# A change to a kernel

A Trainium2 kernel in Tile. Each change is traced through the code before it is run; then its result is given, and at the end why.

## The inputs

The reference program's inputs, by name, type and shape:

~~~text
L0_attn_x_seq: float32 [4, 1024, 128]
L0_attn_Wq: float32 [128, 128]
L0_attn_bq: float32 [128]
L0_attn_Wk: float32 [128, 128]
L0_attn_bk: float32 [128]
L0_attn_Wv: float32 [128, 128]
L0_attn_bv: float32 [128]
L0_attn_gamma: float32 []
L0_ffn_w_router: float32 [8, 128]
L0_ffn_w1: float32 [8, 128, 176]
L0_ffn_w2: float32 [8, 176, 128]
L0_ffn_w3: float32 [8, 128, 176]
L0_c: float32 [4, 128]
L0_wmod: float32 [128, 768]
L1_attn_Wq: float32 [4, 128, 128]
L1_attn_bq: float32 [4, 128]
L1_attn_Wk: float32 [4, 128, 128]
L1_attn_bk: float32 [4, 128]
L1_attn_Wv: float32 [4, 128, 128]
L1_attn_bv: float32 [4, 128]
L1_attn_Wo: float32 [4, 128, 128]
L1_attn_bo: float32 [4, 128]
L1_attn_W1: float32 [4, 128, 512]
L1_attn_b1: float32 [4, 512]
L1_attn_W2: float32 [4, 512, 128]
L1_attn_b2: float32 [4, 128]
L1_attn_g1: float32 [4, 128]
L1_attn_be1: float32 [4, 128]
L1_attn_g2: float32 [4, 128]
L1_attn_be2: float32 [4, 128]
L1_attn_gf: float32 [128]
L1_attn_bef: float32 [128]
L1_ffn_Wr: float32 [128, 8]
L1_ffn_br: float32 [8]
L1_ffn_W1: float32 [8, 128, 256]
L1_ffn_b1: float32 [8, 256]
L1_ffn_W2: float32 [8, 256, 128]
L1_ffn_b2: float32 [8, 128]
L1_c: float32 [4, 128]
L1_wmod: float32 [128, 768]
L2_attn_W_write: float32 [128, 128]
L2_attn_W_read: float32 [128, 128]
L2_attn_W_beta: float32 [1, 128]
L2_attn_decay: float32 [1]
L2_ffn_Wr: float32 [128, 8]
L2_ffn_br: float32 [8]
L2_ffn_W1: float32 [8, 128, 512]
L2_ffn_b1: float32 [8, 512]
L2_ffn_W2: float32 [8, 512, 128]
L2_ffn_b2: float32 [8, 128]
L2_c: float32 [4, 128]
L2_wmod: float32 [128, 768]
L3_attn_Wq: float32 [128, 128]
L3_attn_bq: float32 [128]
L3_attn_Wk: float32 [128, 128]
L3_attn_bk: float32 [128]
L3_attn_Wv: float32 [128, 128]
L3_attn_bv: float32 [128]
L3_attn_Wa: float32 [1, 128]
L3_attn_ba: float32 [1]
L3_attn_Wb: float32 [1, 128]
L3_attn_bb: float32 [1]
L3_attn_Wg: float32 [128, 128]
L3_attn_bg: float32 [128]
L3_attn_Wo: float32 [128, 128]
L3_attn_bo: float32 [128]
L3_ffn_Wp1: float32 [128, 128]
L3_ffn_bp1: float32 [128]
L3_ffn_Wp2: float32 [128, 8]
L3_ffn_bp2: float32 [8]
L3_ffn_W1: float32 [8, 128, 256]
L3_ffn_b1: float32 [8, 256]
L3_ffn_W2: float32 [8, 256, 128]
L3_ffn_b2: float32 [8, 128]
L3_ffn_Wo: float32 [128, 128]
L3_ffn_bo: float32 [128]
L3_c: float32 [4, 128]
L3_wmod: float32 [128, 768]
~~~

## The kernel

This version passes the check below. Parts that the changes do not touch are left out, as marked.

~~~python
from contextlib import ExitStack
import numpy as np
import concourse.bass as bass
import concourse.tile as tile
from concourse import mybir
from concourse._compat import with_exitstack
F32 = mybir.dt.float32
I32 = mybir.dt.int32
AF = mybir.ActivationFunctionType
ALU = mybir.AluOpType
AX = mybir.AxisListType
P = 128
B = 4
T = 1024
NS = T // P
NT = B * T
NC = NT // 512
NTL = NT // P
E = 8
L0H = 176
L0J = E * L0H // P
# ... lines 22 to 27 stand in the diff
    for name, width in spec:
        at[name] = (n, n + width)
        n += width
    return at, n
_CONST, _CONST_N = _layout(
    [("ident", P), ("rank8", E), ("iota8", E), ("pidx", 1), ("p1", 1), ("n128", 1),
     ("mu", P), ("hm", 4), ("hsel", 16), ("bm", P), ("e_ji", P), ("e_ij", P), ("row1", P), ("lvl", 7 * P)]
)
_COLS_SPEC = [(f"c{i}", B) for i in range(4)] + [("l0_bq", 1), ("l0_bk", 1)]
for _i in range(L1L):
    _COLS_SPEC += [(f"l1_{n}{_i}", 1) for n in ("bq", "bk", "bo", "b2", "g1", "be1", "g2", "be2")]
    _COLS_SPEC += [(f"l1_b1{_i}", 4)]
_COLS_SPEC += [("l1_gf", 1), ("l1_bef", 1), ("l1f_b1", 2 * E)]
_COLS_SPEC += [(f"l3_{n}", 1) for n in ("bq", "bk", "bg", "bo", "fbp1", "fbo")]
_COLS, _COLS_N = _layout(_COLS_SPEC)
_ROWS, _ROWS_N = _layout(
    [("l0_gamma", 1), ("l0_bk", P), ("l0_bv", P), ("l1_bv", L1L * P), ("l1f_br", E), ("l2_decay", 1),
     ("l2f_br", E), ("l3_bv", P), ("l3_bab", 2), ("l3f_bp2", E)]
)
_W0, _W0_N = _layout(
    [("wq", P), ("wk", P), ("wkv", 2 * P), ("wr", E), ("w1", E * L0H), ("w3", E * L0H), ("w2", L0J * P),
     ("sel", E * L0H)]
)
_W1, _W1_N = _layout(
    [("wq", L1L * P), ("wk", L1L * P), ("wv", L1L * P), ("wo", L1L * P), ("w1", L1L * 4 * P),
     ("w2", L1L * 4 * P), ("wr", E), ("fw1", E * 2 * P), ("fw2", E * 2 * P), ("fb2", P)]
)
_W2, _W2_N = _layout([("wwrite", P), ("wbeta", 1), ("wread", P), ("wr", E)])
_W3, _W3_N = _layout(
    [("wq", P), ("wk", P), ("wv", P), ("wab", 2), ("wg", P), ("wo", P), ("wp1", P), ("wp2", E), ("fwo", P)]
)
G2_N = 512 + 512 + 4 + 1
G3_N = 256 + 256 + 2 + 1
def _constants():
    i = np.arange(P)
    out = np.zeros((P, _CONST_N), np.float32)
    def put(name, a):
        lo, hi = _CONST[name]
        out[:, lo:hi] = np.asarray(a, np.float32).reshape(P, hi - lo)
    row, col = i[:, None], i[None, :]
    put("ident", row == col)
    put("mu", row <= col)
    lvl = []
    for k in range(7):
        s = 1 << k
        lvl.append((row // (2 * s) == col // (2 * s)) & ((row // s) % 2 == 1) & ((col // s) % 2 == 0))
    put("lvl", np.stack(lvl, 1))
    put("e_ji", np.maximum(col - row, 0))
    put("e_ij", np.maximum(row - col, 0))
    put("row1", np.broadcast_to(col + 1, (P, P)))
    put("n128", np.full(P, P))
    put("p1", i + 1)
    put("pidx", i)
    put("iota8", np.broadcast_to(np.arange(E), (P, E)))
# ... lines 82 to 89 left out
class Flow:
# ... lines 91 to 94 left out
    def __init__(self):
        self.clock = dict.fromkeys(("PE", "DVE", "ACT", "POOL", "SP"), 0.0)
        self.free, self.marks, self.table = {}, {}, None
# ... lines 98 to 103 left out
    def mark(self, key, later=0.0):
        self.marks[key] = self.at + later
    def _start(self, chain):
# ... lines 107 to 116 left out
        if what == "wait":
            return max(chain["t"], self.marks[arg]) if arg in self.marks else None
# ... lines 119 to 123 left out
    def run(self, chains):
        live = [{"gen": g, "t": 0.0, "want": None, "rank": 0.0, "no": i} for i, g in enumerate(chains)]
        while live:
# ... lines 127 to 137 left out
            first = min(s for s, _ in ready)
            at, c = next((s, c) for s, c in ready if s <= first + self.SLACK)
# ... lines 140 to 168 left out
def run(table=None, **engines):
    return ("run", (table, engines))
# ... lines 171 to 175 left out
def rank(r):
    return ("rank", r)
def spawn(chain):
    return ("spawn", chain)
def wait(key):
    return ("wait", key)
# ... lines 182 to 193 left out
def adaln_stack_kernel(ctx: ExitStack, tc: tile.TileContext, a):
# ... lines 195 to 198 left out
    lnp = ctx.enter_context(tc.tile_pool(name="norm", bufs=2))
# ... lines 200 to 238 left out
    first = _CONST["rank8"][0], _ROWS["l1_bv"][0]
    nc.scalar.dma_start(cols, a["cols"])
    nc.sync.dma_start(cst[:, : first[0]], a["consts"][:, : first[0]])
    nc.scalar.dma_start(rows[:, : first[1]], a["rows"][: first[1]].partition_broadcast(P))
# ... lines 243 to 262 left out
    x4, h4 = steps(x), steps(h)
    def chunk(t, c):
        return t[:, c * 512 : (c + 1) * 512]
    def load_x(lo, hi):
        nc.sync.dma_start(x4[:, :, lo:hi, :], steps(a["x"])[:, :, lo:hi, :])
# ... lines 268 to 286 left out
    mods = [cp.tile([P, 6, B], F32, name=f"mod{i}") for i in range(4)]
# ... lines 288 to 306 left out
    with tc.tile_pool(name="modp", bufs=1) as mp:
# ... lines 308 to 310 left out
        nc.scalar.dma_start(cst[:, first[0] :], a["consts"][:, first[0] :])
# ... lines 312 to 315 left out
        nc.scalar.dma_start(rows[:, first[1] :], a["rows"][first[1] :].partition_broadcast(P))
# ... lines 317 to 330 left out
    def layernorm(src, dst, affine):
# ... lines 332 to 345 left out
        if len(affine) == 1:
            S.activation(dst, v4(xn), AF.Identity, scale=affine[0][0], bias=affine[0][1])
        else:
            for t in range(4):
                S.activation(
                    dst[:, t, :], xn[:, t * P : (t + 1) * P], AF.Identity, scale=affine[t][0], bias=affine[t][1]
                )
    def mod_col(i, k, b):
        return mods[i][:, k, b : b + 1]
    def ln_step(i, n):
        layernorm(x4[:, :, n, :], h4[:, :, n, :], [(mod_col(i, 1, b), mod_col(i, 0, b)) for b in range(B)])
    def ln_chunk(i, c):
        b = c // 2
        layernorm(v4(chunk(x, c)), v4(chunk(h, c)), [(mod_col(i, 4, b), mod_col(i, 3, b))])
    def add_gated_step(i, n, val):
        for b in range(B):
            V.scalar_tensor_tensor(x4[:, b, n, :], val[:, b, :], mod_col(i, 2, b), x4[:, b, n, :], ALU.mult, ALU.add)
    def add_gated_chunk(i, c, val):
        V.scalar_tensor_tensor(chunk(x, c), val, mod_col(i, 5, c // 2), chunk(x, c), ALU.mult, ALU.add)
# ... lines 365 to 371 left out
    def stock(fl, kind, n, shape=(P, B, P), dt=F32):
# ... lines 373 to 379 left out
    def norm(fl, src, dst, affine):
        xb = yield from one("xt")
        pb = yield from one("ps")
        p = v4(pb.t)
        yield run(PE=4 * TR_LEN)
        for t in range(4):
            PE.transpose(p[:, t, :], src[:, t, :], ident)
        xt = xb.t
        yield run(ACT=COPY_LEN)
        S.copy(xt, p)
        fl.give(pb)
        st, mv = (yield from one("st")), (yield from one("mv"))
        ve, rs = (yield from one("ve")), (yield from one("rs"))
        yield run(DVE=1.74)
        for t in range(4):
            V.bn_stats(st.t[:, t, :], xt[:, t, :])
        for t in range(4):
            V.bn_aggr(mv.t[:, t, :], st.t[:, t, :])
        yield run(POOL=1.3)
        G.tensor_scalar(ve.t, mv.t[:, :, 1], 1e-5, None, ALU.add)
        G.tensor_tensor(rs.t, ve.t, mhalf, ALU.pow)
        yield run(DVE=4 * STT_LEN)
        for t in range(4):
            V.tensor_scalar(
                xt[:, t, :], xt[:, t, :], mv.t[:, t, 0:1], rs.t[:, t : t + 1], ALU.subtract, ALU.mult
            )
        fl.give(st, mv, ve, rs)
        pb = yield from one("ps")
        p = v4(pb.t)
        yield run(PE=4 * TR_LEN)
        for t in range(4):
            PE.transpose(p[:, t, :], xt[:, t, :], ident)
        fl.give(xb)
        if len(affine) == 1:
            yield run(ACT=0.78)
            S.activation(dst, p, AF.Identity, scale=affine[0][0], bias=affine[0][1])
        else:
            yield run(ACT=2.28)
            for t in range(4):
                S.activation(dst[:, t, :], p[:, t, :], AF.Identity, scale=affine[t][0], bias=affine[t][1])
        fl.give(pb)
# ... lines 421 to 427 left out
    def route_stock(fl, n_gd=3, n_gt=2):
# ... lines 429 to 438 left out
    def route(fl, n, wr, bias):
# ... lines 440 to 444 left out
        yield run(PE=0.8)
        for b in range(B):
            mm(lg[:, b, :], h4[:, b, n, :], wr)
        yield run(DVE=0.5)
# ... lines 449 to 479 left out
        yield run(PE=4 * TR_LEN)
# ... lines 481 to 483 left out
        yield run(ACT=COPY_LEN)
        S.copy(flat(gt.t)[:E, :], pb.t[:E, :])
        fl.give(pb)
        yield run(SP=0.2)
        nc.sync.dma_start(gd.t, flat(gt.t)[:E, :])
        fl.mark(("gates", n), 2.5)
        return gt, gd
    def l0():
        pw_rows = [once(f"pw{i}", (P, P // 2 + P)) for i in range(2)]
        g2, grow = small("pw_g", (P, 8)), once("pw_row", (P, P))
        dec, g128 = pw_rows[1][:, P // 2 :], g2[:, 7:8]
        dw = dec[:, P - 1 : P]
        fl = flow()
        psum = banks()
        fl.stock("ps", psum[:7])
        fl.stock("po", psum[7:])
        norm_stock(fl, 3)
        route_stock(fl)
        fl.stock("o", [v4(norm_tile(tag)) for tag in ("ln_xc", "ln_sq", "ln_xn")])
        for kind, n in (("q", 2), ("k", 1), ("kd", 2), ("at", 2), ("qs", 2)):
            stock(fl, kind, n)
        stock(fl, "va", 2, (P, B, P + 1))
        stock(fl, "s", 2, (P, B, P + 1))
        stock(fl, "rd", 2, (P, 2))
        stock(fl, "fu", 4, (P, 512))
        stock(fl, "gate", 12, (P, 512))
        stock(fl, "wm", 1, (P, 6 * P))
        for b in fl.free["va"]:
            G.memset(b.t[:, :, P : P + 1], 1.0)
        ready, states, routed, gates, pos = {}, {-1: None}, {}, {}, {}
        def powers():
            half_p = P // 2
            yield rank(-1.5)
            V.tensor_copy(g2[:, 0:1], R("l0_gamma"))
            yield run(DVE=7 * 0.1)
            for k in range(1, 8):
                V.tensor_tensor(g2[:, k : k + 1], g2[:, k - 1 : k], g2[:, k - 1 : k], ALU.mult)
            for t in pw_rows:
                G.memset(t[:, :half_p], 0.0)
            G.tensor_copy(pw_rows[0][:, half_p:], ident)
            for k in range(7):
                src, dst, s = pw_rows[k % 2], pw_rows[1 - k % 2], 1 << k
                yield run(DVE=0.35)
                V.scalar_tensor_tensor(
                    dst[:, half_p:], src[:, half_p - s : half_p - s + P], g2[:, k : k + 1], src[:, half_p:],
                    ALU.mult, ALU.add,
                )
            fl.mark("dec")
            V.tensor_copy(grow[:, 0:1], g2[:, 0:1])
            for k in range(7):
                s = 1 << k
                yield run(DVE=0.16)
                V.tensor_scalar(grow[:, s : 2 * s], grow[:, :s], g2[:, k : k + 1], None, ALU.mult)
            fl.mark("grow")
# ... lines 538 to 545 stand in the diff
                nc.sync.dma_start(wm.t, a[f"wmod{i}"])
                fl.mark(("wm", i), 12.0)
                yield wait(("wm", i))
# ... lines 549 to 554 stand in the diff
                yield rank(n - 2)
                yield from norm(fl, x4[:, :, n, :], h4[:, :, n, :], affine(0))
                yield from prep_step(n)
        def prep_step(n):
            hn = h4[:, :, n, :]
            qb, kb = (yield from one("q")), (yield from one("k"))
            for o, nm in ((qb, "q"), (kb, "k")):
                pb = yield from one("ps")
                yield run(PE=mm_len(512))
                mm(v4(pb.t), W(0, "w" + nm), hn)
                yield run(ACT=act_len(512))
                S.activation(o.t, v4(pb.t), AF.Relu, bias=C("l0_b" + nm))
                fl.give(pb)
            yield wait("dec")
            va, kd = (yield from one("va")), (yield from one("kd"))
            pv, pk = yield take("ps", 2)
            yield run(PE=4 * mm_len(P) + 4 * TR_LEN)
            for b in range(B):
                mm(v4(pv.t)[:, b, :], h4[:, b, n, :], W(0, "wkv", 1))
            for b in range(B):
                PE.transpose(v4(pk.t)[:, b, :], kb.t[:, b, :], ident)
            yield run(DVE=dve_len(512), ACT=act_len(512))
            V.tensor_tensor(va.t[:, :, :P], v4(pv.t), rep(R("l0_bv"), B), ALU.add)
            S.activation(kd.t, v4(pk.t), AF.Copy, scale=dw)
            fl.give(pv, pk)
            at = yield from one("at")
            pb = yield from one("ps")
            yield run(PE=4 * mm_len(P))
            for b in range(B):
                mm(v4(pb.t)[:, b, :], kb.t[:, b, :], qb.t[:, b, :])
            yield run(DVE=dve_len(512))
            V.tensor_tensor(at.t, v4(pb.t), rep(dec, B), ALU.mult)
            fl.give(pb, kb)
            qs = None
            if n:
                yield wait("grow")
                qs = yield from one("qs")
                yield run(POOL=pool_len(512))
                G.tensor_tensor(qs.t, qb.t, rep(grow, B), ALU.mult)
            fl.give(qb)
            ready[n] = va, kd, at, qs
            fl.mark(("prep", n))
        def halves_of(pbs):
            return [pb.t[:, : 2 * (P + 1)].rearrange("p (a b) -> p a b", a=2) for pb in pbs]
        def state():
            for n in range(NS - 1):
                yield rank(n - 2)
                yield wait(("prep", n))
                va, kd, _, _ = ready[n]
                s = yield from one("s")
                pbs = yield take("ps", 2)
                yield run(PE=4 * mm_len(P + 1))
                for b in range(B):
                    mm(halves_of(pbs)[b // 2][:, b % 2, :], kd.t[:, b, :], va.t[:, b, :])
                yield run(DVE=2 * dve_len(2 * P + 2))
                for i, p in enumerate(halves_of(pbs)):
                    b2 = slice(2 * i, 2 * i + 2)
                    if n:
                        V.scalar_tensor_tensor(s.t[:, b2, :], states[n - 1].t[:, b2, :], g128, p, ALU.mult, ALU.add)
                    else:
                        V.tensor_copy(s.t[:, b2, :], p)
                fl.give(*pbs)
                states[n] = s
                fl.mark(("s", n))
        def attn():
            for n in range(NS):
                yield rank(n - 1)
                yield wait(("prep", n))
                va, kd, at, qs = ready.pop(n)
                if n:
                    yield wait(("s", n - 1))
                s = states[n - 1]
                o = yield from one("o")
                pbs = yield take("ps", 2)
                yield run(PE=(1.79 if n else 0.9))
                for b in range(B):
                    p = halves_of(pbs)[b // 2][:, b % 2, :]
                    mm(p, at.t[:, b, :], va.t[:, b, :], True, n == 0)
                    if n:
                        mm(p, qs.t[:, b, :], s.t[:, b, :], False, True)
                rds = yield take("rd", 2)
                yield run(DVE=0.7)
                for rd, p in zip(rds, halves_of(pbs)):
                    V.tensor_scalar(rd.t, p[:, :, P], 1e-6, None, ALU.add)
                    V.reciprocal(rd.t, rd.t)
                yield run(ACT=4 * 0.39)
                for b in range(B):
                    p = halves_of(pbs)[b // 2][:, b % 2, :P]
                    S.activation(o.t[:, b, :], p, AF.Copy, scale=rds[b // 2].t[:, b % 2 : b % 2 + 1])
                fl.give(*pbs, *rds, at)
                if n:
                    fl.give(qs)
                if n < NS - 1:
                    yield wait(("s", n))
                fl.give(va, kd)
                if n:
                    fl.give(s)
                pb = yield from one("ps")
                yield run(PE=4 * TR_LEN)
                for b in range(B):
                    PE.transpose(v4(pb.t)[:, b, :], o.t[:, b, :], ident)
                fl.give(o)
                yield run(DVE=4 * STT_LEN)
                add_gated_step(0, n, v4(pb.t))
                fl.give(pb)
                fl.mark(("x", n))
        def router():
            for n in range(NS):
                yield rank(n)
                yield wait(("x", n))
                yield from norm(fl, x4[:, :, n, :], h4[:, :, n, :], affine(3))
                gt, gd = yield from route(fl, n, W(0, "wr"), None)
                fl.give(gt)
                routed[n] = gd
                fl.mark(("routed", n))
        def gate_loads():
            for n in range(NS):
                yield rank(n)
                yield wait(("gates", n))
                yield wait(("routed", n))
                gd = routed.pop(n)
                for j in range(L0J):
                    g = yield from one("gate")
                    lo = j * P
                    cuts = [lo] + [e * L0H for e in range(E + 1) if lo < e * L0H < lo + P] + [lo + P]
                    yield run(SP=0.2 * len(cuts))
                    for c0, c1 in zip(cuts, cuts[1:]):
                        e = c0 // L0H
                        nc.sync.dma_start(g.t[c0 - lo : c1 - lo, :], gd.t[e, :].partition_broadcast(c1 - c0))
                    gates[n, j] = g
                    fl.mark(("gate", n, j), 3.0)
                fl.give(gd)
        def experts(w, ways):
            for i in range(w, NS * L0J, ways):
                n, j = divmod(i, L0J)
                yield rank(n + 4 + j / L0J)
                yield wait(("gate", n, j))
                hn = h4[:, :, n, :]
                u = yield from one("fu")
                pa, pb = yield take("ps", 2)
                yield run(PE=2 * mm_len(512))
                mm(v4(pa.t), W(0, "w1", j), hn)
                mm(v4(pb.t), W(0, "w3", j), hn)
                yield run("silu", ACT=act_len(512))
                S.activation(u.t, pa.t, AF.Silu)
                yield run(DVE=dve_len(512))
                V.tensor_tensor(u.t, u.t, pb.t, ALU.mult)
                fl.give(pa, pb)
                g = gates.pop((n, j))
                yield run(POOL=pool_len(512))
                G.tensor_tensor(u.t, u.t, g.t, ALU.mult)
                fl.give(g)
                if n not in pos:
                    pos[n] = None
                    pos[n] = [(yield from one("po")), 0]
                    fl.mark(("po", n))
                yield wait(("po", n))
                yield run(PE=mm_len(512))
                po, k = pos[n]
                mm(po.t, W(0, "w2", j), u.t, k == 0, k == L0J - 1)
                pos[n][1] += 1
                fl.give(u)
                if k == L0J - 1:
                    yield run(DVE=4 * STT_LEN)
                    for b in range(B):
                        V.scalar_tensor_tensor(
# ... lines 721 to 728 stand in the diff
                        ("y1", 2), ("fu", 5)):
            stock(fl, kind, n)
        stock(fl, "fe", 1, (P, 2, B, P))
        stock(fl, "a3", 2, (P, 3, B, P))
        three = new(wide, [P, 3 * 512], "three", bufs=1)
        fl.stock("ps", [ps() for _ in range(3)])
        fl.stock("acc", [acc()])
        fl.stock("sp", [[three[:, 512 * i : 512 * i + 512] for i in range(3)] + [acc()]])
        norm_stock(fl, 3)
        fl.stock("az", [v4(norm_tile(tag)) for tag in ("ln_xc", "ln_sq", "ln_xn")])
        stock(fl, "qx", 2, (P, 4, B, P))
        stock(fl, "vz", 2, (P, B, 544))
        stock(fl, "ard", 2, (P, B, 16))
        for b in fl.free["vz"]:
            G.memset(b.t, 0.0)
# ... lines 744 to 750 stand in the diff
        def prep(which):
            for l in range(L1L):
                for n in range(which, NS, 2):
                    yield rank(l * NS + n + ahead)
                    yield wait(("y", l, n))
                    yield from prep_step(l, n)
        def prep_step(l, n):
            yn = y4[:, :, n, :]
            qb, kb = (yield from one("aq")), (yield from one("ak"))
            eb = yield from one("fe")
            es = [eb.t[:, i] for i in range(2)]
            for e, o, nm in zip(es, (qb, kb), "qk"):
                pb = yield from one("ps")
                yield run(PE=mm_len(512))
                mm(v4(pb.t), W(1, "w" + nm, l), yn)
                yield run(DVE=dve_len(512), ACT=act_len(512))
                V.tensor_scalar(flat(e), pb.t, C(f"l1_b{nm}{l}"), 0.0, ALU.add, ALU.min)
                S.activation(flat(o.t), pb.t, AF.Relu, bias=C(f"l1_b{nm}{l}"))
                fl.give(pb)
            vb = yield from one("av")
            vp = yield from one("ps")
            yield run(PE=4 * mm_len(P))
            for b in range(B):
                mm(v4(vp.t)[:, b, :], y4[:, b, n, :], W(1, "wv", l))
            yield run("exp", ACT=1.1)
            both = eb.t.rearrange("p i b t -> p (i b t)")
            S.activation(both, both, AF.Exp)
            yield run(POOL=2 * pool_len(512))
            for e, o in zip(es, (qb, kb)):
                G.tensor_tensor(o.t, o.t, e, ALU.add)
            fl.give(eb)
            q, k = qb.t, kb.t
            lo = _ROWS["l1_bv"][0] + l * P
            yield run(DVE=dve_len(512))
            V.tensor_tensor(vb.t, v4(vp.t), rep(rows[:, lo : lo + P], B), ALU.add)
            fl.give(vp)
            kt = yield from one("akt")
            kp = yield from one("ps")
            yield run(PE=4 * TR_LEN)
            for b in range(B):
                PE.transpose(v4(kp.t)[:, b, :], k[:, b, :], ident)
            yield run(ACT=COPY_LEN)
            S.copy(kt.t, v4(kp.t))
            fl.give(kp)
            if n or l:
                yield wait(("ks", l, n - 1) if n else ("ks", l - 1, NS - 1))
            qc = yield from one("tmp")
            cb = yield from one("ps")
            cum = v4(cb.t)
            yield run(PE=4 * mm_len(P))
            for b in range(B):
                mm(cum[:, b, :], kt.t[:, b, :], mu)
            if n:
                yield run(DVE=4 * STT_LEN + 0.15)
                for b in range(B):
                    V.scalar_tensor_tensor(
# ... lines 807 to 902 left out
        def state():
            for l, n in every:
                yield rank(l * NS + n)
                yield wait(("aprep", l, n))
                _, _, kt, vb, _, _, _ = ready[l, n]
                if n < NS - 1:
                    if n:
                        t = yield from one("tmp")
                    kp = yield from one("ps")
                    yield run(PE=4 * mm_len(P))
                    for b in range(B):
                        mm(v4(kp.t)[:, b, :], kt.t[:, b, :], vb.t[:, b, :])
                    if n:
                        yield run(DVE=dve_len(512))
                        V.tensor_tensor(t.t, v4(kp.t), rep(K("bm"), B), ALU.mult)
                        fl.give(kp)
                        yield wait(("inter", l, n))
                        yield run(POOL=pool_len(512))
                        G.tensor_tensor(kv, kv, t.t, ALU.add)
                        fl.give(t)
                    else:
                        if l:
                            yield wait(("inter", l - 1, NS - 1))
                        yield run(DVE=dve_len(512))
                        V.tensor_tensor(kv, v4(kp.t), rep(K("bm"), B), ALU.mult)
                        fl.give(kp)
                fl.give(kt, vb)
                fl.mark(("kv", l, n))
        def values():
            for l, n in every:
# ... lines 933 to 936 left out
                if n:
                    yield wait(("kv", l, n - 1))
                    q = ready[l, n][0].t
                    yield run(PE=4 * mm_len(P))
                    for b in range(B):
                        PE.matmul(
                            num[:, b, :], kv[:, b, :], q[:, b, :], start=b == 0, stop=False, skip_group_check=True
# ... lines 944 to 962 left out
        def attn_out():
            for l, n in every:
                yield rank(l * NS + n)
                yield wait(("num", l, n))
                nb = nums.pop((l, n))
                qb, kb, kt, vb, rb, qx, vz = ready.pop((l, n))
                at = yield from one("tmp")
                yield run(DVE=dve_len(512))
                V.tensor_tensor(at.t, v4(nb.t), rb.t, ALU.mult)
                fl.give(nb, qb, kb, rb, qx, vz)
                z = yield from one("az")
                pb = yield from one("ps")
                yield run(PE=mm_len(512))
                mm(v4(pb.t), W(1, "wo", l), at.t)
                fl.give(at)
                yield run(DVE=dve_len(512))
                V.scalar_tensor_tensor(z.t, v4(pb.t), C(f"l1_bo{l}"), y4[:, :, n, :], ALU.add, ALU.add)
                fl.give(pb)
                ready["z", l, n] = z
                fl.mark(("z", l, n))
        def tail(which):
            for l in range(L1L):
                for n in range(which, NS, 2):
                    yield rank(l * NS + n + behind)
                    yield wait(("z", l, n))
                    yield from tail_step(l, n, ready.pop(("z", l, n)))
        def tail_step(l, n, z):
            y1 = yield from one("y1")
            yield from norm(fl, z.t, y1.t, [(C(f"l1_g1{l}"), C(f"l1_be1{l}"))])
            fl.give(z)
            us = []
            for f in range(4):
                u = yield from one("fu")
                pb = yield from one("ps")
                yield run(PE=mm_len(512))
                mm(pb.t, W(1, "w1", 4 * l + f), flat(y1.t))
                yield run("gelu", ACT=act_len(512))
                S.activation(flat(u.t), pb.t, AF.Gelu, bias=C(f"l1_b1{l}", f))
                fl.give(pb)
                us.append(u)
            po = yield from one("ps")
            for f in range(4):
                yield run(PE=mm_len(512))
                mm(po.t, W(1, "w2", 4 * l + f), flat(us[f].t), f == 0, f == 3)
                fl.give(us[f])
            yield run(DVE=dve_len(512))
            V.scalar_tensor_tensor(flat(y1.t), po.t, C(f"l1_b2{l}"), flat(y1.t), ALU.add, ALU.add)
            fl.give(po)
            yn = y4[:, :, n, :]
            yield from norm(fl, y1.t, yn, [(C(f"l1_g2{l}"), C(f"l1_be2{l}"))])
            fl.give(y1)
            fl.mark(("y", l + 1, n))
            if l == L1L - 1:
                o = yield from one("y1")
                yield from norm(fl, yn, o.t, [(C("l1_gf"), C("l1_bef"))])
                yield run(DVE=4 * STT_LEN)
                add_gated_step(1, n, o.t)
                fl.give(o)
                fl.mark(("x", 1, n))
        chains = [attn_out(), state(), values(), mask_dve(), mask_act(), scores()]
        return chains + [tail(0), tail(1), prep(0), prep(1), first()], kv
    def l1_ffn(fl):
        route_stock(fl, NS, 0)
        stock(fl, "rex", 2, (P, B, E))
        for kind in ("po", "gate", "gt", "gb"):
            fl.free.setdefault(kind, [])
        routed, gates, pos, biases = {}, {}, {}, {}
        def router():
            for n in range(NS):
                yield rank(ROUTE + n)
                yield wait(("x", 1, n))
                affine = [(mod_col(1, 4, b), mod_col(1, 3, b)) for b in range(B)]
                yield from norm(fl, x4[:, :, n, :], h4[:, :, n, :], affine)
                gt, gd = yield from route(fl, n, W(1, "wr"), R("l1f_br"))
                fl.give(gt)
                routed[n] = gd
                fl.mark(("routed", n))
        def gate_loads():
            for n in range(NS):
                yield rank(ROUTE + n)
                yield wait(("gates", n))
                yield wait(("routed", n))
                gd = routed.pop(n)
                gb = yield from one("gb")
                yield run(SP=0.2)
                nc.sync.dma_start(gb.t[:E, :], gd.t)
                biases[n] = gb
                fl.mark(("bias", n), 3.0)
                for e in range(E):
                    g = yield from one("gate")
                    yield run(SP=0.2)
                    nc.sync.dma_start(flat(g.t), gd.t[e, :].partition_broadcast(P))
                    gates[n, e] = g
                    fl.mark(("gate", n, e), 3.0)
                fl.give(gd)
        def experts(w, ways):
            for i in range(w, NS * E, ways):
                n, e = divmod(i, E)
                yield rank(EXPERT + n + e / E)
                yield wait(("gate", n, e))
                hn = h4[:, :, n, :]
                g = gates.pop((n, e))
                if n not in pos:
                    pos[n] = None
                    yield wait(("bias", n))
                    pos[n] = [(yield from one("po")), 0]
                    yield run(PE=mm_len(512))
                    gb = biases.pop(n)
                    mm(pos[n][0].t, W(1, "fb2")[:E, :], flat(gb.t)[:E, :], True, False)
                    fl.give(gb)
                    fl.mark(("po", n))
                yield wait(("po", n))
                us = yield take("fu", 2)
                for j, u in enumerate(us):
                    pa = yield from one("ps")
                    yield run(PE=mm_len(512))
                    mm(v4(pa.t), W(1, "fw1", 2 * e + j), hn)
                    yield run(ACT=act_len(512))
                    S.activation(flat(u.t), pa.t, AF.Relu, bias=C("l1f_b1", 2 * e + j))
                    fl.give(pa)
                yield run(DVE=dve_len(512), POOL=pool_len(512))
                V.tensor_tensor(us[0].t, us[0].t, g.t, ALU.mult)
                G.tensor_tensor(us[1].t, us[1].t, g.t, ALU.mult)
                fl.give(g)
                yield run(PE=2 * mm_len(512))
                po, k = pos[n]
                for j, u in enumerate(us):
                    mm(po.t, W(1, "fw2", 2 * e + j), flat(u.t), False, k == E - 1 and j == 1)
                pos[n][1] += 1
                fl.give(*us)
                if k == E - 1:
                    yield run(DVE=4 * STT_LEN)
                    for b in range(B):
                        V.scalar_tensor_tensor(
                            x4[:, b, n, :], v4(po.t)[:, b, :], mod_col(1, 5, b), x4[:, b, n, :], ALU.mult, ALU.add
                        )
                    fl.give(po)
                    fl.mark(("xe", n))
        return [router(), gate_loads()] + [experts(w, 3) for w in range(3)]
# ... lines 1102 to 1114 left out
        yield run(PE=4 * TR_LEN)
        for b in range(B):
            PE.transpose(v4(pb.t)[:, b, :], lv[0].t[:, b, :], ident)
        yield run(DVE=dve_len(512))
# ... lines 1119 to 1145 left out
        yield run(PE=4 * 0.13 + 4 * 0.07)
# ... lines 1147 to 1150 left out
        yield run(ACT=2 * 0.37)
# ... lines 1152 to 1155 left out
        yield run(PE=4 * 0.13)
        for b in range(B):
            mm(v4(pb.t)[lo, b, lo], tb.t[lo, b, lo], db.t[lo, b, lo])
        yield run(DVE=0.45)
# ... lines 1160 to 1172 left out
        yield run(PE=4 * TR_LEN)
        for b in range(B):
            PE.transpose(v4(pb.t)[:, b, :], src[:, b, :], ident)
        yield run(ACT=COPY_LEN)
# ... lines 1177 to 1180 left out
        yield run(DVE=2.14)
# ... lines 1182 to 1188 left out
        yield run(POOL=1.0)
        G.tensor_tensor(rn.t, ns.t, mhalf, ALU.pow)
        yield run(DVE=4 * STT_LEN)
# ... lines 1192 to 1195 left out
        yield run(PE=4 * TR_LEN)
        for b in range(B):
            PE.transpose(v4(pb.t)[:, b, :], kt[:, b, :], ident)
        yield run(ACT=COPY_LEN)
# ... lines 1200 to 1202 left out
        yield run(DVE=4 * STT_LEN)
# ... lines 1204 to 1218 left out
    def l2_l3(fl, ways):
# ... lines 1220 to 1240 left out
        def norms2(w):
            for n in range(w, NS, 2):
                yield rank(LAST + n - 2)
                yield wait(("xe", n))
                affine = [(mod_col(2, 1, b), mod_col(2, 0, b)) for b in range(B)]
                yield from norm(fl, x4[:, :, n, :], h4[:, :, n, :], affine)
# ... lines 1247 to 1253 left out
        def prep_step2(n, w):
            hn = h4[:, :, n, :]
# ... lines 1256 to 1259 left out
            for half in range(2):
# ... lines 1261 to 1263 left out
                for j in range(2):
                    mm(p[:, j, :], h4[:, 2 * half + j, n, :], w2v)
# ... lines 1266 to 1312 left out
            fl.mark(("prep", 2, n))
        w2v = wts[2][:, _W2["wwrite"][0] : _W2["wbeta"][1]]
        news2, states2 = {}, {-1: None}
        def state2():
            for n in range(NS):
                yield rank(LAST + 0 + n - 4)
                yield wait(("prep", 2, n))
# ... lines 1320 to 1354 left out
        def out2():
            for n in range(NS):
# ... lines 1357 to 1374 left out
                V.tensor_tensor(o2.t, v4(pb.t), h4[:, :, n, :], ALU.add)
# ... lines 1376 to 1383 left out
        experts = {}
        def norms2f():
            for n in range(NS):
                yield rank(LAST + n - 1)
                yield wait(("x", 2, n))
                affine = [(mod_col(2, 4, b), mod_col(2, 3, b)) for b in range(B)]
                yield from norm(fl, x4[:, :, n, :], h4[:, :, n, :], affine)
                yield run(DVE=dve_len(512) + 0.15)
                V.tensor_reduce(part if n else mean, h4[:, :, n, :], AX.X, ALU.add)
# ... lines 1393 to 1395 left out
        def choose2():
# ... lines 1397 to 1415 left out
            experts[2] = ws
            fl.mark("experts2", 2.0)
        order = [2 * b + half for half in range(2) for b in range(B)]
        def ffn2(w):
            for i in range(w, NC, 2):
# ... lines 1421 to 1423 left out
                wt = experts[2][c // 2].t
                hc = chunk(h, c)
                po = yield from one("ps")
                for f in range(4):
# ... lines 1428 to 1435 left out
                    mm(po.t, wt[:, 512 + f * P : 512 + (f + 1) * P], flat(u.t), f == 0, f == 3)
# ... lines 1437 to 1439 left out
                S.activation(flat(o.t), po.t, AF.Identity, bias=wt[:, 1028:1029])
                fl.give(po)
# ... lines 1442 to 1445 left out
                if i == NC - 1:
                    for k in range(NC):
                        yield wait(("x3", k))
                    fl.give(*experts.pop(2))
        def norms3(w):
            for i in range(w, NC, 2):
# ... lines 1452 to 1454 left out
                affine = [(mod_col(3, 1, c // 2), mod_col(3, 0, c // 2))]
                yield from norm(fl, v4(chunk(x, c)), v4(chunk(h, c)), affine)
# ... lines 1457 to 1465 left out
        def prep_step3(n, w):
            hn = h4[:, :, n, :]
# ... lines 1468 to 1479 left out
            for half in range(2):
# ... lines 1481 to 1483 left out
                for j in range(2):
                    mm(p[:, j, :], h4[:, 2 * half + j, n, :], w3v)
# ... lines 1486 to 1578 left out
            fl.mark(("prep", 3, n))
        def state3():
            for n in range(NS):
                yield rank(LAST + 20 + n - 4)
                yield wait(("prep", 3, n))
# ... lines 1584 to 1635 left out
        def out3():
            for n in range(NS):
# ... lines 1638 to 1666 left out
                mm(v4(pb.t), W(3, "wg"), h4[:, :, n, :])
# ... lines 1668 to 1691 left out
        def norms3f():
            for n in range(NS):
                yield rank(LAST + 19 + n)
                yield wait(("x", 3, n))
                affine = [(mod_col(3, 4, b), mod_col(3, 3, b)) for b in range(B)]
                yield from norm(fl, x4[:, :, n, :], h4[:, :, n, :], affine)
            fl.mark("last")
        def choose3():
# ... lines 1700 to 1731 left out
            experts[3] = ws
            fl.mark("experts3", 2.0)
        def ffn3(w):
            for c in range(w, NC, 3):
                yield rank(LAST + 40 + c)
                yield wait("experts3")
                wt = experts[3][c // 2].t
                hc = chunk(h, c)
                po = yield from one("ps")
                for f in range(2):
# ... lines 1742 to 1749 left out
                    mm(po.t, wt[:, 256 + f * P : 256 + (f + 1) * P], flat(u.t), f == 0, f == 1)
# ... lines 1751 to 1753 left out
                S.activation(flat(o.t), po.t, AF.Identity, bias=wt[:, 514:515])
                fl.give(po)
# ... lines 1756 to 1767 left out
        chains = [choose2(), choose3(), state2(), out2(), state3(), out3()]
        chains += [prep2(w) for w in range(ways)] + [norms2(w) for w in range(2)] + [norms2f()]
        chains += [ffn2(w) for w in range(2)] + [norms3(w) for w in range(2)]
        chains += [prep3(w) for w in range(ways)] + [norms3f()] + [ffn3(w) for w in range(3)]
        return chains
    def rest():
        nonlocal wide
        ways = 3
        fl = flow()
        attn, kv = l1_attn(fl)
        chains = attn + l1_ffn(fl) + l2_l3(fl, ways)
# ... lines 1779 to 1799 left out
        def over(mark, kind, n, cut=whole, to=None):
# ... lines 1801 to 1805 left out
        def weights_over():
# ... lines 1807 to 1818 left out
            for n in range(NS):
                yield wait(("xe", n))
            hand_over([wts[1][:, lo["wr"] + G2_N * k : lo["wr"] + G2_N * (k + 1)] for k in range(4)], "w")
        def banks_over():
# ... lines 1823 to 1826 left out
            hand_over([quad.t[3]], "po")
# ... lines 1828 to 1830 left out
        def gates_over():
            yield rank(99)
            yield wait(("xe", NS - 1))
# ... lines 1834 to 1836 left out
            for _ in range(2):
                b = yield from one("po")
# ... lines 1839 to 1844 left out
        chains += [banks_over(), weights_over(), gates_over()]
        chains += [over(prepared, *k) for k in (("aq", 3), ("ak", 3), ("akt", 2), ("av", 2), ("rb", 2), ("rde", 1))]
        chains += [over(prepared, "fe", 1, quarters), over(prepared, "qx", 2, quarters), over(prepared, "vz", 2, quarters)]
        chains += [over(("num", *last), "a1", 2), over(("num", *last), "a3", 2, quarters)]
        chains += [over(spread_out, "tmp", 2), over(("x", 1, NS - 1), "y1", 2), over(("num", *last), "acc", 1, whole, "po")]
# ... lines 1850 to 1855 left out
        with in_order():
            fl.run(chains + [norm_tiles_over()])
# ... lines 1858 to 1950 left out
~~~

## The check

Each version is built for the chip and then run in the instruction-level simulator with its race detector on. The run must end, and the outputs must be finite and agree with the reference within bounds. A version can fail by a data race, a semaphore race, a deadlock, NaN or inf, wrong values, a read of memory that it has not written, or a refusal by the build. The simulator fills memory that was never written with NaN and refuses most reads of bytes that still belong to an earlier tile. Tile gives a tile its slot at its first write; tiles of one tag take their slots in the order in which the code first writes them, while other ready work may be reordered; a deadlock over slots is found when the kernel is built.

## Change 1, to the kernel above

~~~diff
--- before.py
+++ after.py
@@ -22,6 +22,7 @@
 L1L = 4
 ROUTE, LAST, EXPERT = 30, 52, 40
 GATES = 4
+NORMS1 = 6
 BIG = 3.0e38
 def _layout(spec):
     at, n = {}, 0
@@ -538,8 +539,8 @@
         def affine(k):
             return [(mod_col(0, k + 1, b), mod_col(0, k, b)) for b in range(B)]
         def modulations():
-            yield wait(("po", 3))
             for i in range(1, 4):
+                yield wait(("po", i - 1))
                 yield rank(NS + i)
                 wm = yield from one("wm")
                 yield run(SP=0.2)
@@ -549,6 +550,7 @@
                 pb = yield from one("ps")
                 yield run("silu", PE=6 * 0.22, DVE=3.0, ACT=0.3)
                 modulate(i, wm.t, pb.t[:, : 6 * B].rearrange("p (k b) -> p k b", b=B))
+                fl.mark(("mod", i))
                 fl.give(wm, pb)
         def prep(w):
             for n in range(w, NS, 2):
@@ -721,8 +723,16 @@
                             x4[:, b, n, :], v4(po.t)[:, b, :], mod_col(0, 5, b), x4[:, b, n, :], ALU.mult, ALU.add
                         )
                     fl.give(po)
+                    fl.mark(("xe", n))
+        def norms1():
+            yield wait(("mod", 1))
+            for n in range(NORMS1):
+                yield rank(n + 4.5)
+                yield wait(("xe", n))
+                affine = [(mod_col(1, 1, b), mod_col(1, 0, b)) for b in range(B)]
+                yield from norm(fl, x4[:, :, n, :], h4[:, :, n, :], affine)
         with in_order():
-            fl.run([powers(), state(), attn(), prep(0), prep(1), router(), gate_loads(), modulations()] + [experts(w, 4) for w in range(4)])
+            fl.run([powers(), state(), attn(), prep(0), prep(1), router(), gate_loads(), modulations(), norms1()] + [experts(w, 4) for w in range(4)])
     def l1_attn(fl):
         y4 = h4
         for kind, n in (("aq", 3), ("ak", 3), ("akt", 2), ("av", 2), ("rb", 2), ("tmp", 2), ("rde", 1), ("a1", 2),
@@ -744,7 +754,9 @@
         kv, ks = once("kv", (P, B, P)), once("ks", (P, B))
         ahead, behind = -3, 1
         def first():
-            for n in range(NS):
+            for n in range(NORMS1):
+                fl.marks["y", 0, n] = 0.0
+            for n in range(NORMS1, NS):
                 yield rank(n + ahead)
                 yield from norm(fl, x4[:, :, n, :], y4[:, :, n, :], [(mod_col(1, 1, b), mod_col(1, 0, b)) for b in range(B)])
                 fl.mark(("y", 0, n))
~~~

### Trace

1. The diff, hunk by hunk.
 - `NORMS1 = 6`: a new module constant.
 - `modulations()`: the single wait on `("po", 3)` becomes a wait on `("po", i - 1)` per trip. Touches `wm` (one buffer), one `ps` bank, `mods[1..3]`.
 - The same chain adds `fl.mark(("mod", i))` after `modulate`.
 - `experts` in `l0` adds `fl.mark(("xe", n))` after `fl.give(po)`.
 - New chain `norms1()`: reads `x4[:, :, n, :]` and `mods[1]`, writes `h4[:, :, n, :]` for n = 0..5, and takes `xt`, `ps`, `st`, `mv`, `ve`, `rs`. It joins the `fl.run` list.
 - `first()` in `l1_attn`: marks `("y", 0, n)` at 0.0 for n = 0..5 and normalises only n = 6, 7.

2. Names and scopes. `NORMS1` is global and is read by both generators. Inside `norms1`, `affine = [...]` is an assignment in that function's own scope, so it does not shadow `def affine(k)` for `prep` and `router`. `fl` in `norms1` is the flow of `l0`. `fl` in `first` is the parameter of `l1_attn`, created in `rest` by `fl = flow()`. The two mark tables are separate, so `("xe", n)` of `l0` cannot satisfy the `("xe", n)` waits of `l2_l3`.

3. Modulation waits. For i = 1, 2, 3 the keys are `("po", 0)`, `("po", 1)`, `("po", 2)`. `experts` marks `("po", n)` once for each n, when the single `po` buffer has been taken. Does reaching `("po", 0)` depend on `mods[1]`? Step 0 uses `mod_col(0, ...)`, `W(0, ...)` and gates, none from `modulations`. There is no circle.

4. Reuse of `wm`. Trip i = 1 takes the buffer, loads it, and waits on its mark. `modulate(1, wm.t, ...)` is then called with no yield inside the call, and the buffer is given back. Trip i = 2 therefore emits its DMA after the readers of trip 1. Tile tracks this reuse of the same bytes. The mark's 12.0 is only a time in the model; the data dependency is on the tile itself. The body of `modulate` is left out; its arguments are unchanged.

5. Who writes `mods[1]` before `norms1` reads it? `yield wait(("mod", 1))` precedes the loop, and the mark follows `modulate(1, ...)`. The first `mod_col(1, 1, b)` is therefore emitted after its write. The affine pair is `mod_col(1, 1, b)`, `mod_col(1, 0, b)`, exactly the pair that `first()` uses. No unwritten column is read.

6. Does `norms1` overwrite `h4` while experts still need it? `hn = h4[:, :, n, :]` is read by `mm(v4(pa.t), W(0, "w1", j), hn)` and the `w3` twin. L0J = 8*176/128 = 11. For n = 0 the indices i = 0..10 are spread over four chains: w=0 has 0,4,8; w=1 has 1,5,9; w=2 has 2,6,10; w=3 has 3,7. Each pass emits its `w1` and `w3` matmuls before its `w2` matmul, and only the latter raises `pos[n][1]`. Value k = 10 is read only by the eleventh `w2`, whichever j it belongs to. By then all 22 reads of `hn` have been emitted.
 - Middle, n = 3: i = 33..43, again 11 passes, with the same count.
 - Last, n = 5: i = 55..65. Steps 6 and 7 (i = 66..87) read other columns of `h4`.
 The write is thus emitted later than every read, and Tile adds the write-after-read wait between TensorE and ScalarE.

7. Other readers of step n in `h4`: `prep_step` uses `hn` for q, k and v, then marks `("prep", n)`. `attn` waits on it and marks `("x", n)`, and only then does `router` normalise step n and read it for the logits. The gates come from that route, so every `("gate", n, j)` is later. The writes have the order prep, router, norms1.

8. Is `x4` final for step n? The four `scalar_tensor_tensor` calls are emitted before `fl.give(po)` and the mark, inside `if k == L0J - 1`. `attn` wrote its part before `("x", n)`. No later printed line in `l0` writes step n, so the new norm reads the same `x` that `first()` read.

9. Stocks. `norm_stock(fl, 3)` now serves four users: two `prep` chains, `router` and `norms1`. Can they block each other? `norm` takes `xt`, then one `ps`, and returns that bank before asking for `st`, `mv`, `ve`, `rs`, always in that order. Its second `ps` is requested while only `xt` is held. Printed `ps` holders such as `experts`, `prep_step` and `modulations` return banks without asking for `xt`; `attn` waits for `rd`, whose only printed user is `attn` itself. Part of `route` is left out, but `norm` holds nothing that the printed part of `route` asks for. A fourth user is a delay, not a circle.

10. New operands. They are those of the existing `norm`: transposes into PSUM, a ScalarE copy out, VectorE statistics, and GpSimd on `ve` and `rs` in SBUF only. The Trainium skill's page on PSUM bars GpSimd from PSUM, and `mv`, filled by `bn_aggr`, is a norm stock that `first()` already passes to the same GpSimd call. No new buffer is allocated, so no space sum changes.

11. Handover to the next phase. `first()` sets keys `("y", 0, 0)` to `("y", 0, 5)` on its first advance, before any yield; `prep` waits on `("y", l, n)`, the same tuple. `y4 = h4`, so the data is where `norms1` put it. n = 6 and 7 are written by `first` and then marked. All 8 steps are covered, each once. `fl.run` loops `while live`, so `norms1` has finished before `rest` starts. Marks at 0.0 only tell the model the data is old; the dependency from the ScalarE write in `l0` to the TensorE read in `l1` rests on the tile `h`.

12. Weighing. The riskiest new access is the early overwrite of `h4[:, :, n, :]` in `l0`. It is closed by the mark placed under `if k == L0J - 1`, with Tile's own semaphores behind it. What remains is the unseen body of `modulate` and of the scheduler, which the diff leaves unchanged. The forecast is that the version passes.

Verdict before the run: it passes the check (chance of passing: 88 in 100).

### Result

The version passed the check. It also gave the right result on a Trainium2 chip.

## Why change 1 passed

A near version read memory that it had not written, or went out of bounds:

~~~text
RuntimeError: Attempt to read data for sbuf tensor mod1_96 (id: 16) accessed memory that's uninitialized
~~~

From that version to this one:

~~~diff
--- before.py
+++ after.py
@@ -23,4 +23,5 @@
 ROUTE, LAST, EXPERT = 30, 52, 40
 GATES = 4
+NORMS1 = 6
 BIG = 3.0e38
 def _layout(spec):
@@ -539,6 +540,6 @@
             return [(mod_col(0, k + 1, b), mod_col(0, k, b)) for b in range(B)]
         def modulations():
-            yield wait(("po", 3))
             for i in range(1, 4):
+                yield wait(("po", i - 1))
                 yield rank(NS + i)
                 wm = yield from one("wm")
@@ -550,4 +551,5 @@
                 yield run("silu", PE=6 * 0.22, DVE=3.0, ACT=0.3)
                 modulate(i, wm.t, pb.t[:, : 6 * B].rearrange("p (k b) -> p k b", b=B))
+                fl.mark(("mod", i))
                 fl.give(wm, pb)
         def prep(w):
@@ -724,5 +726,6 @@
                     fl.mark(("xe", n))
         def norms1():
-            for n in range(NS):
+            yield wait(("mod", 1))
+            for n in range(NORMS1):
                 yield rank(n + 4.5)
                 yield wait(("xe", n))
@@ -751,6 +754,11 @@
         kv, ks = once("kv", (P, B, P)), once("ks", (P, B))
         ahead, behind = -3, 1
-        for n in range(NS):
-            fl.marks["y", 0, n] = 0.0
+        def first():
+            for n in range(NORMS1):
+                fl.marks["y", 0, n] = 0.0
+            for n in range(NORMS1, NS):
+                yield rank(n + ahead)
+                yield from norm(fl, x4[:, :, n, :], y4[:, :, n, :], [(mod_col(1, 1, b), mod_col(1, 0, b)) for b in range(B)])
+                fl.mark(("y", 0, n))
         def prep(which):
             for l in range(L1L):
@@ -1025,5 +1033,5 @@
                 fl.mark(("x", 1, n))
         chains = [attn_out(), state(), values(), mask_dve(), mask_act(), scores()]
-        return chains + [tail(0), tail(1), prep(0), prep(1)], kv
+        return chains + [tail(0), tail(1), prep(0), prep(1), first()], kv
     def l1_ffn(fl):
         route_stock(fl, NS, 0)
~~~

The riskiest place is the first use of `mod_col(1, 1, b)` and `mod_col(1, 0, b)` in `norms1`. These columns of `mods[1]` are filled by `modulate(1, ...)` in another chain. In this design the generators' order fixes the order in which instructions are emitted, and a read emitted ahead of its only write has no earlier writer to depend on. `yield wait(("mod", 1))` before the loop, with `fl.mark(("mod", i))` after `modulate`, puts the write first.

The near version had neither line. Its `norms1` waited only for `("xe", n)`, starting at n = 0, while `modulations` held back until `("po", 3)`. Its message names `mod1_96`, uninitialized, which matches the name `mod{i}` for i = 1. The message does not name the reading instruction; likely it is the affine `S.activation` of the first norm in `norms1`. The rule comes from the code and the message.

The other new hazard, overwriting step n of `h4` early, is closed by the `("xe", n)` mark under `if k == L0J - 1`: all 11 passes have emitted their `w1` and `w3` reads by then. Moving the waits to `("po", i - 1)` lets the modulation be ready sooner; whether the old wait plus the new mark would pass is not run.

The trace in hindsight. The forecast was right. Step 5 decided it: `norms1` waits for `("mod", 1)`, which is marked after `modulate(1, ...)`. Step 12 ranked the overwrite of `h4` above this, while the near version's run shows the read of `mods[1]` was the place that broke.

Recounted: L0J = 1408/128 = 11, i = 55..65 for n = 5, i = 66..87 for the last two steps, 22 reads per step.

Steps 4 and 5 rested on the left-out body of `modulate`, and step 2 on the left-out `flow()` for separate mark tables. The pass settles the doubts about `modulate` and about a block over the norm stock in step 9.

To carry over. When a new chain of generators reads a buffer that another chain of the same `fl.run` fills, check that it waits, directly or through other chains, on a mark placed after that very write; a mark for its other input, here `("xe", n)`, does not order it unless the chain that sets that mark has itself waited behind that write.
